# A change to a kernel

A Trainium2 kernel in Tile. Each change is traced through the code before it is run; then its result is given, and at the end why.

## The inputs

From the reference program:

~~~python
kernel_name = 'mk_prb_d1_jaxref_r4_92c536'
~~~

The reference program's inputs, by name, type and shape:

~~~text
L0_attn_x: float32 [4, 1024, 256]
L0_attn_W_qkv: float32 [256, 768]
L0_attn_b_qkv: float32 [768]
L0_attn_W_out: float32 [256, 256]
L0_attn_b_out: float32 [256]
L0_ffn_w_gate: float32 [16, 256]
L0_ffn_w1_e: float32 [16, 128, 256]
L0_ffn_w3_e: float32 [16, 128, 256]
L0_ffn_w2_e: float32 [16, 256, 128]
L0_ffn_w1_s: float32 [256, 256]
L0_ffn_w3_s: float32 [256, 256]
L0_ffn_w2_s: float32 [256, 256]
~~~

## The kernel

This version passes the check below. Parts that the changes do not touch are left out, as marked.

~~~python
from contextlib import ExitStack
import concourse.bass as bass
import concourse.tile as tile
from concourse import mybir
from concourse.masks import make_identity
from concourse._compat import with_exitstack
F32 = mybir.dt.float32
I32 = mybir.dt.int32
AF = mybir.ActivationFunctionType
ALU = mybir.AluOpType
AX = mybir.AxisListType
PSUM = bass.MemoryType.PSUM
P = 128
B, T, C = 4, 1024, 256
H, DH = 16, 16
NC_ = C // P
TT = T // P
NT = B * TT
NG = H // 4
E, F = 16, 128
FS = 256
G, EG = 4, 4
TOPK_G, TOPK = 2, 4
VS = DH + 1
VW = H * VS + 16
HALF = 512
QT = 4
SL = 256
R = SL // P
PAIRS = (NT * P * TOPK // P + E - 1 + R - 1) // R
TILES = PAIRS * R
SLOTS = TILES * P
WE = 2 * NC_ * F + C
STEPS = B * NG * 2 * TT
PROJECT = 29
ROUTE_FROM = 9
PUT_FROM = 33
TILES_FROM = 98
SHARED_FROM = 10
SHARED_FIRST = 9
RELOAD_AT = 110
GET_AHEAD = 3
FILL_FROM, FILLS = 9, 8
FFN_AHEAD = 3
# ... lines 45 to 63 left out
):
    nc = tc.nc
    xf = x.rearrange("b t c -> (b t) c")
    outf = out.rearrange("b t c -> (b t) c")
    keep = ctx.enter_context(tc.tile_pool(name="keep", bufs=1))
    dram = ctx.enter_context(tc.tile_pool(name="dram", bufs=1, space=bass.MemoryType.DRAM))
    banks = ctx.enter_context(tc.tile_pool(name="banks", bufs=8, space=PSUM))
    k = Kit(tc, banks)
    k.ident = keep.tile([P, P], F32, name="ident")
    make_identity(nc, k.ident)
    power = keep.tile([P, QT], F32, name="power")
    nc.gpsimd.memset(power, -0.5)
    k.slot_i = keep.tile([P, NT, TOPK], I32, name="slot_i")
    k.wk = keep.tile([P, NT, TOPK], F32, name="wk")
    k.tile_e = keep.tile([P, TILES], I32, name="tile_e")
    wqkv_sb = keep.tile([P, NC_, 3 * C + E], F32, name="wqkv_sb")
    bqk_sb = keep.tile([P, 2 * C], F32, name="bqk_sb")
    bv_sb = keep.tile([P, NC_], F32, name="bv_sb")
    wout_sb = keep.tile([P, NC_, C], F32, name="wout_sb")
    cos_sb = keep.tile([P, TT, DH], F32, name="cos_sb")
    sin_sb = keep.tile([P, TT, DH], F32, name="sin_sb")
    k.bo_sb = keep.tile([P, C], F32, name="bo_sb")
    k.w1s_sb = keep.tile([P, NC_, FS], F32, name="w1s_sb")
    k.w3s_sb = keep.tile([P, NC_, FS], F32, name="w3s_sb")
    k.w2s_sb = keep.tile([P, FS // P, C], F32, name="w2s_sb")
    k.xnd = dram.tile([NT * P, C], F32, name="xnd")
    k.xnTd = dram.tile([B, P, NC_, T], F32, name="xnTd")
    k.xs = dram.tile([SLOTS, C], F32, name="xs")
    k.ys = dram.tile([SLOTS, C], F32, name="ys")
    k.we = dram.tile([E * P, WE], F32, name="we")
    k.acc = dram.tile([NT * P, C], F32, name="acc")
    k.xf, k.outf = xf, outf
    att = Attention(ctx, k, wqkv_sb, bqk_sb, bv_sb, wout_sb, cos_sb, sin_sb)
    k.xnTp = ctx.enter_context(tc.tile_pool(name="xnTp", bufs=2))
    xnT = {}
    rt = tc.tile_pool(name="rt", bufs=1, side="right")
    rt_pool = rt.__enter__()
    logits = rt_pool.tile([P, NT, E], F32, name="logits", tag="logits")
    ff = ctx.enter_context(tc.tile_pool(name="ff", bufs=2))
# ... lines 103 to 106 left out
    wg2 = keep.tile([P, NC_, 2, E], F32, name="wg2")
# ... lines 108 to 119 left out
    att.xnT = xnT = norm.xnT
# ... lines 121 to 152 left out
    def weights():
        nc.scalar.dma_start(out=k.w1s_sb, in_=w1s.rearrange("(c p) f -> p c f", p=P))
        nc.scalar.dma_start(out=k.w3s_sb, in_=w3s.rearrange("(c p) f -> p c f", p=P))
        nc.scalar.dma_start(out=k.w2s_sb, in_=w2s.rearrange("(c p) h -> p c h", p=P))
        k.sp(wout_sb, w_out.rearrange("(c p) f -> p c f", p=P))
    def fill(n):
        if n == 0:
            k.zero = ff.tile([P, QT, C], F32, name="zero", tag="st")
            nc.gpsimd.memset(k.zero, 0.0)
        i0, i1 = n * PAIRS // FILLS, (n + 1) * PAIRS // FILLS
        ins = nc.scalar.dma_start(
            out=k.xs[i0 * SL : i1 * SL, :].rearrange("(i p r) c -> p i (r c)", p=P, r=R),
            in_=k.zero[:, :R, :].rearrange("p r c -> p (r c)").unsqueeze(1).to_broadcast(
                [P, i1 - i0, R * C]
            ),
        )
        tc.keep_in_program_order(ins)
# ... lines 170 to 173 left out
    def line_up(n):
        if n < 2 * NC_:
            i, c = divmod(n, NC_)
            w = (w1, w3)[i][c * P : (c + 1) * P, :].rearrange("p (e f) -> p e f", f=F)
            to = of_e[:, :, n * F : (n + 1) * F]
        else:
            w = w2.rearrange("p (e f) -> p e f", f=C)
            to = of_e[:, :, 2 * NC_ * F :]
        nc.scalar.dma_start(out=to, in_=w)
# ... lines 183 to 191 left out
    tiles, ex = None, None
# ... lines 193 to 197 left out
        n, first = done["shared"], SHARED_FIRST * len(shared) // (NT * P // SL)
# ... lines 199 to 215 left out
                done["tiles"] = step
        return now
    def ex_pool():
        return tc.tile_pool(name="ex", bufs=2, side="right")
    def advance():
        nonlocal routing
        if routing is not None and next(routing, "end") == "end":
            routing = None
            rt.__exit__(None, None, None)
    ex = ExitStack()
    now = pieces(0)
    for step in range(STEPS):
# ... lines 228 to 232 left out
        bits = []
# ... lines 234 to 238 left out
        if step > done.get("tiles", STEPS):
            if beside.got == 0:
                ex.close()
                beside.rows = att.rows = ctx.enter_context(
                    tc.tile_pool(name="gp", bufs=4, side="right")
# ... lines 244 to 246 left out
        then = pieces(step + 1) if step + 1 < STEPS else []
# ... lines 248 to 251 left out
class Kit:
    def __init__(self, tc, banks):
        self.tc, self.nc, self.banks = tc, tc.nc, banks
        self.last_sp = self.last_exp = None
        self.ranking = self.slots_known = False
        self.summed = self.shared_rows = 0
    def pe(self, ins):
        self.tc.keep_in_program_order(ins)
    def bank(self, shape, name):
        return self.banks.tile(shape, F32, name=name, tag="b")
    def sp(self, out, in_):
        ins = self.nc.sync.dma_start(out=out, in_=in_)
        self.tc.keep_in_program_order(ins)
        self.last_sp = ins.ins
    def paced(self, ins):
        self.tc.add_manual_dep(
            ins,
            self.pace.name,
            mybir.DependencyInfo(mybir.DependencyClass.Sync, mybir.DependencyReason.DATA),
            reason="pace",
        )
    def rows(self, dram, t, n):
        return dram[t * P : (t + n) * P, :].rearrange("(t p) c -> p t c", p=P)
class Norm:
    def __init__(self, k, att, ff, keep, logits, power):
        self.k, self.nc, self.att, self.ff = k, k.nc, att, ff
        self.logits, self.power = logits, power
        self.gates = {3: (2, 3, 4, 5), 5: (6, 7)}
        self.less = keep.tile([P, NT], F32, name="less")
        self.sq = keep.tile([P, NT], F32, name="sq")
        self.x4, self.xnT, self.part, self.lg = {}, {}, {}, {}
        self.mv, self.rstd, self.off, self.scaled = {}, {}, {}, None
    def load(self, q):
        k, att = self.k, self.att
        if q < 2:
            self.x4[q] = att.one.tile([P, QT, C], F32, name=f"x4_{q}", tag=("oc", "acc")[q])
        elif q < 6:
            of = att.qT if q < 4 else att.kT
            if q % 2 == 0:
                of[1, 0] = att.three.tile(
# ... lines 292 to 294 left out
        else:
            self.x4[q] = self.ff.tile([P, QT, C], F32, name=f"x4_{q}", tag="st")
        k.sp(self.x4[q], k.rows(k.xf, q * QT, QT))
    def stats(self, q):
        nc, ff = self.nc, self.ff
        mv = self.mv[q] = ff.tile([P, QT, 2], F32, name=f"mv_{q}", tag="mv", bufs=5)
        out = []
        for i in range(QT):
            st = ff.tile([P, nc.vector.BN_STATS_DIM], F32, name=f"st_{q}_{i}", tag="bn", bufs=4)
            out.append(lambda i=i, st=st: nc.vector.bn_stats(out=st, in_=self.x4[q][:, i, :]))
            out.append(lambda i=i, st=st: nc.vector.bn_aggr(out=mv[:, i, :], in_=st))
        return out
    def power_of(self, q):
        nc, ff, mv = self.nc, self.ff, self.mv[q]
        rstd = self.rstd[q] = ff.tile([P, QT], F32, name=f"rstd_{q}", tag="rstd", bufs=8)
        keep = self.k.tc.keep_in_program_order
        keep(nc.gpsimd.tensor_scalar_add(mv[:, :, 1], mv[:, :, 1], 1e-5))
        keep(nc.gpsimd.tensor_tensor(rstd, mv[:, :, 1], self.power, ALU.pow))
    def stats_later(self):
        nc, ff = self.nc, self.ff
        other = [
            self.att.pes.tile([P, HALF], F32, name=f"other_{i}", tag="es")[:, j * C : (j + 1) * C]
# ... lines 317 to 321 left out
        def total(q, i):
            n = q * QT + i
            keep(nc.scalar.activation(
                other[n % 2], self.x4[q][:, i, :], AF.Identity, accum_out=self.less[:, n : n + 1]
            ))
        def square(q, i):
            n = q * QT + i
            keep(nc.scalar.activation(
                other[2 + n % 2], self.x4[q][:, i, :], AF.Square,
                bias=self.less[:, n : n + 1], accum_out=self.sq[:, n : n + 1],
            ))
        def mean(q):
            less = self.less[:, q * QT : (q + 1) * QT]
            keep(nc.gpsimd.tensor_scalar_mul(less, less, -1.0 / C))
        def power(q):
            if q < first:
                self.power_of(q)
                off = self.off[q] = ff.tile([P, QT], F32, name=f"off_{q}", tag="off", bufs=6)
# ... lines 340 to 345 left out
            rstd = self.rstd[q] = ff.tile([P, QT], F32, name=f"rstd_{q}", tag="rstd", bufs=8)
            keep(nc.gpsimd.tensor_tensor(rstd, sq, self.power, ALU.pow))
            off = self.off[q] = ff.tile([P, QT], F32, name=f"off_{q}", tag="off", bufs=6)
            keep(nc.gpsimd.tensor_tensor(off, self.less[:, at], rstd, ALU.mult))
        first, last = 5, NT // QT
# ... lines 351 to 360 left out
        return out, on_vector, powers
    def first(self, q):
        nc = self.nc
        for op in self.stats(q):
# ... lines 365 to 375 left out
    def scale(self, q):
        nc = self.nc
        for i in range(QT):
            x = self.x4[q][:, i, :]
            scale = nc.scalar.activation(
                x, x, AF.Identity,
                bias=self.off[q][:, i : i + 1], scale=self.rstd[q][:, i : i + 1],
            )
            if q < 4:
                self.k.tc.keep_in_program_order(scale)
    def store(self, q):
        k = self.k
        k.sp(k.rows(k.xnd, q * QT, QT), self.x4[q])
    def turn(self, q, pair):
        nc, k = self.nc, self.k
        b, hf = divmod(q, 2)
        if hf == 0 and pair == 0 and b < 2:
            self.xnT[b] = k.xnTp.tile([P, NC_, T], F32, name=f"xnT_{b}", tag="xnT")
        if pair == 0:
            if b < 2:
                self.part[q] = self.xnT[b][:, :, hf * HALF : (hf + 1) * HALF]
            else:
                self.part[q] = self.att.one.tile(
                    [P, NC_, HALF], F32, name=f"xnTq_{q}", tag=("oc", "acc")[hf]
                )
        pt = k.bank([P, NC_, 2, P], f"pt_{q}_{pair}")
# ... lines 402 to 412 left out
    def gate(self, qs):
        nc, k = self.nc, self.k
        ps = k.bank([P, HALF], f"pg_{qs[0]}")
# ... lines 416 to 425 left out
        lg = self.ff.tile([P, R, C], F32, name=f"lg_{qs[0]}", tag="y", bufs=3)
# ... lines 427 to 430 left out
        ps = k.bank([P, QT, 4, 32], f"plg_{qs[0]}")
# ... lines 432 to 444 left out
    def moves(self, step):
        k = self.k
        q = step + 3
        if q < NT // QT:
            with k.tc.issue_after(k.last_exp or k.pace):
                self.scale(q)
        if step + 2 < NT // QT:
            self.store(step + 2)
        if 4 <= step + 1 < NT // QT:
            b, hf = divmod(step + 1, 2)
            k.sp(k.xnTd[b][:, :, hf * HALF : (hf + 1) * HALF], self.part[step + 1])
    def pieces(self, step, own):
        out = []
        if step + 2 < NT // QT:
            out += [lambda: self.turn(step + 2, 0), lambda: self.turn(step + 2, 1)]
        if own:
            out.append(own.pop(0))
        if step in self.gates:
            out.append(lambda: self.gate(self.gates[step]))
        if step - 1 in self.gates:
            out.append(lambda: self.logits_of(self.gates[step - 1]))
        return out + own
def route(k, one, logits, tensor):
# ... lines 468 to 471 left out
    def tile_(shape, name, tag=None, bufs=None):
        return one.tile(shape, F32, name=name, tag=tag or name, bufs=bufs)
    with k.tc.issue_after(k.rotary):
        before = tile_([P, P], "before")
# ... lines 476 to 482 left out
        step_i = one.tile([P, ns], I32, name="step_i")
# ... lines 484 to 486 left out
        tile_i = one.tile([P, TILES], I32, name="tile_i")
# ... lines 488 to 526 left out
    def rank(dst, vals, m, tag, eng):
        for d in range(1, m):
            ge = tile_([P, NT, m - d], f"ge_{tag}_{d}", tag="ge", bufs=2)
            nc.vector.tensor_tensor(ge, vals[:, :, : m - d], vals[:, :, d:], ALU.is_ge)
            eng.tensor_tensor(dst[:, :, d:], dst[:, :, d:], ge, ALU.add)
            eng.tensor_tensor(dst[:, :, : m - d], dst[:, :, : m - d], ge, ALU.subtract)
            yield
# ... lines 534 to 540 left out
    def each(a):
        return a.rearrange("p t g -> p (t g)").unsqueeze(2).to_broadcast([P, n, EG])
# ... lines 543 to 561 left out
    def by_tile():
        ps = k.bank([P, nb, P], "per_ps")
        for b in range(nb):
            k.pe(
                nc.tensor.matmul(
                    ps[:, b, :], lhsT=flat[:, b * P : (b + 1) * P], rhs=ones, start=True, stop=True
                )
            )
        nc.scalar.copy(per, ps)
        tensor.append(add_up)
    def add_up():
        ps = k.bank([P, NT, E], "ahead")
# ... lines 574 to 599 left out
        ahead.append(slot)
    tensor.append(by_tile)
    while not ahead:
        yield
    yield
# ... lines 605 to 608 left out
    nc.vector.tensor_tensor(
        more,
        counts.unsqueeze(2).to_broadcast(shape),
        steps.unsqueeze(1).to_broadcast(shape),
        ALU.is_gt,
    )
    yield
    nte = tile_([P, E], "nte")
    nc.vector.tensor_reduce(out=nte, in_=more, axis=AX.X, op=ALU.add)
    yield
    frm = tile_([P, E], "frm")
# ... lines 620 to 626 left out
    yield
    part = tile_([P, E, E], "part", tag="ge", bufs=2)
    nc.vector.tensor_tensor(part, lower, nte.unsqueeze(1).to_broadcast([P, E, E]), ALU.mult)
    yield
    nc.vector.tensor_reduce(out=frm, in_=part, axis=AX.X, op=ALU.add)
    end = tile_([P, E], "end")
    nc.vector.tensor_tensor(end, frm, nte, ALU.add)
    nc.vector.tensor_single_scalar(frm, frm, float(P), op=ALU.mult)
    yield
    nc.vector.tensor_tensor(slot, slot, frm.unsqueeze(1).to_broadcast([P, NT, E]), ALU.add)
    yield
    def take(vals, dst):
        for i in range(TOPK):
            of = tile_([P, NT, E], f"of_{i}", tag="ge", bufs=2)
            nc.vector.scalar_tensor_tensor(of, rk, float(i), vals, ALU.is_equal, ALU.mult)
            yield
            nc.vector.tensor_reduce(out=dst[:, :, i], in_=of, axis=AX.X, op=ALU.add)
            yield
    slot_k = tile_([P, NT, TOPK], "slot_k", tag="allow")
    yield from take(slot, slot_k)
    nc.vector.tensor_copy(k.slot_i, slot_k)
    k.slots_known = True
    yield
    ended = [tile_([P, TILES], f"ended_{i}") for i in range(2)]
    nc.gpsimd.memset(ended[0], 0.0)
    for e in range(E):
        nc.vector.scalar_tensor_tensor(
            ended[(e + 1) % 2], tile_f, end[:, e : e + 1], ended[e % 2], ALU.is_ge, ALU.add
        )
        yield
# ... lines 657 to 661 left out
    wsum = tile_([P, NT], "wsum")
    nc.vector.tensor_reduce(out=wsum, in_=wk, axis=AX.X, op=ALU.add)
    nc.vector.tensor_scalar_add(wsum, wsum, 1e-6)
    yield
    nc.vector.reciprocal(wsum, wsum)
    yield
    nc.vector.tensor_tensor(wk, wk, wsum.unsqueeze(2).to_broadcast([P, NT, TOPK]), ALU.mult)
class Beside:
    def __init__(self, k, xnT, ff):
        self.k, self.nc, self.tc, self.xnT, self.ff = k, k.nc, k.tc, xnT, ff
        self.rows4, self.held, self.later = {}, [], []
        self.got = self.put_next = 0
        self.back = {1}
        self.yg = self.sum = None
    def tick(self):
        due, self.later = self.later, []
        for f in due:
            f()
    def flush(self):
        while self.later or self.held:
            if self.held:
                self.add()
            self.tick()
    def hidden(self, xT, ws, tag):
        nc, k = self.nc, self.k
        ph = k.bank([P, 2, SL], f"ph_{tag}")
        share = SL // len(ws)
        for n in range(2):
            for r, w in enumerate(ws):
                at = slice(r * share, (r + 1) * share)
                for c in range(NC_):
                    k.pe(
                        nc.tensor.matmul(
                            ph[:, n, at], lhsT=w[n][:, c, :], rhs=xT[:, c, at],
                            start=(c == 0), stop=(c == NC_ - 1),
                        )
                    )
        th = self.ff.tile([P, SL], F32, name=f"th_{tag}", tag="th")
        nc.scalar.activation(th, ph[:, 0, :], AF.Tanh, scale=0.5)
        nc.vector.scalar_tensor_tensor(th, th, 1.0, ph[:, 0, :], ALU.add, ALU.mult)
        gu = self.ff.tile([P, SL], F32, name=f"gu_{tag}", tag="gu", bufs=3)
        nc.vector.tensor_tensor(gu, th, ph[:, 1, :], ALU.mult)
        return gu
    def shared_units(self):
        units = []
        for blk in range(NT * P // SL):
            units += self.shared_block(blk)
        return units
    def shared_block(self, blk):
        k, nc = self.k, self.nc
        b, at = divmod(blk * SL, T)
        st = {"gu": []}
        def half(c, n):
            ph = k.bank([P, SL], f"ph_s{blk}_{c}_{n}")
            w = (k.w1s_sb, k.w3s_sb)[n]
            for i in range(NC_):
                k.pe(
                    nc.tensor.matmul(
                        ph, lhsT=w[:, i, c * P : (c + 1) * P],
                        rhs=self.xnT[b][:, i, at : at + SL],
                        start=(i == 0), stop=(i == NC_ - 1),
                    )
                )
            return ph
        def gate(c):
            def run():
                if c == 0:
                    st["x"] = self.ff.tile([P, R, C], F32, name=f"xb_{blk}", tag="y", bufs=3)
                    k.sp(st["x"], k.rows(k.xf, blk * R, R))
                    nc.gpsimd.tensor_tensor(
                        st["x"], st["x"], k.bo_sb.unsqueeze(1).to_broadcast([P, R, C]), ALU.add
                    )
                if at == 0 and c == 0:
                    self.want(b)
                ph = half(c, 0)
                th = st["th"] = self.ff.tile([P, SL], F32, name=f"th_s{blk}_{c}", tag="th")
                nc.scalar.activation(th, ph, AF.Tanh, scale=0.5)
                nc.vector.scalar_tensor_tensor(th, th, 1.0, ph, ALU.add, ALU.mult)
            return run
        def up(c):
            def run():
                ph = half(c, 1)
                gu = self.ff.tile([P, SL], F32, name=f"gu_s{blk}_{c}", tag="gu", bufs=3)
                nc.vector.tensor_tensor(gu, st["th"], ph, ALU.mult)
                st["gu"].append(gu)
            return run
        def last(r):
            def run():
                po = k.bank([P, C], f"pso_{blk}_{r}")
                for c in range(FS // P):
                    k.pe(
                        nc.tensor.matmul(
                            po, lhsT=st["gu"][c][:, r * P : (r + 1) * P], rhs=k.w2s_sb[:, c, :],
                            start=(c == 0), stop=(c == FS // P - 1),
                        )
                    )
                x = st["x"][:, r, :]
                nc.vector.scalar_tensor_tensor(x, po, 0.5, x, ALU.mult, ALU.add)
                if r == R - 1:
                    self.later.append(store)
            return run
        def store():
            k.sp(k.rows(k.acc, blk * R, R), st["x"])
            k.shared_rows = (blk + 1) * R
        return [gate(0), up(0), gate(1), up(1)] + [last(r) for r in range(R)]
    def want(self, b):
        for n in range(1, B):
            if n not in self.back and n <= min(b + 1, B - 2):
                self.reload(n)
    def reload(self, b):
        k = self.k
        self.back.add(b)
        self.xnT[b] = k.xnTp.tile([P, NC_, T], F32, name=f"xnTb_{b}", tag="xnT")
        k.sp(self.xnT[b], k.xnTd[b])
    def fetch(self, q):
        k = self.k
        self.rows4[q] = self.ff.tile([P, QT, C], F32, name=f"rows_{q}", tag="st")
        k.sp(self.rows4[q], k.rows(k.xnd, q * QT, QT))
    def put(self):
        k, nc, tc = self.k, self.nc, self.tc
        i = self.put_next
        self.put_next += 1
        t, kk = divmod(i, TOPK)
        q = t // QT
        if i == 0:
            self.fetch(0)
            self.fetch(1)
        elif i % (QT * TOPK) == 0 and q + 1 < NT // QT:
            self.fetch(q + 1)
        put = nc.gpsimd.indirect_dma_start(
# ... lines 792 to 797 left out
        tc.add_to_no_dep_group("put", put.ins)
        tc.declare_no_dep(put.ins, group="put", reason="rows of their own")
    def expert_units(self, ex):
        k, nc, tc = self.k, self.nc, self.tc
        got, xTs, gus = {}, {}, {}
        def load(i):
            with tc.issue_after(k.last_sp):
                xg = ex.tile([P, R, C], F32, name=f"xg_{i}", tag="xg")
                nc.sync.dma_start(
                    out=xg, in_=k.xs[i * SL : (i + 1) * SL, :].rearrange("(r p) c -> p r c", r=R)
                )
                w = ex.tile([P, R, WE], F32, name=f"w_{i}", tag="w", bufs=3)
                for r in range(R):
                    n = i * R + r
                    e = nc.sync.value_load(k.tile_e[0:1, n : n + 1], min_val=0, max_val=E - 1)
                    last = nc.sync.dma_start(out=w[:, r, :], in_=k.we[bass.ds(e * P, P), :])
            k.last_sp = last.ins
            got[i] = (xg, w)
        def turn(i):
            xg = got[i][0]
            pt = k.bank([P, NC_, R, P], f"ext_{i}")
            for c in range(NC_):
                for r in range(R):
                    k.pe(nc.tensor.transpose(pt[:, c, r, :], xg[:, r, c * P : (c + 1) * P], k.ident))
            xT = self.ff.tile([P, QT, C], F32, name=f"xT_{i}", tag="st")
            xTs[i] = xT[:, :NC_, :]
            nc.scalar.copy(xTs[i], pt.rearrange("p c r n -> p c (r n)"))
        def outer(i):
            py = k.bank([P, R, C], f"exy_{i}")
            for r in range(R):
                k.pe(
                    nc.tensor.matmul(
                        py[:, r, :], lhsT=gus[i][:, r * P : (r + 1) * P],
                        rhs=got[i][1][:, r, 2 * NC_ * F :], start=True, stop=True,
                    )
                )
            y = self.ff.tile([P, R, C], F32, name=f"y_{i}", tag="y", bufs=3)
            nc.scalar.activation(y, py, AF.Copy, scale=0.5)
            self.later.append(
                lambda: k.sp(
                    k.ys[i * SL : (i + 1) * SL, :].rearrange("(r p) c -> p r c", r=R), y
                )
            )
        def gate_and_up(i):
            gu = 2 * NC_ * F
            return [
                got[i][1][:, r, :gu].rearrange("p (n c f) -> n p c f", n=2, c=NC_) for r in range(R)
            ]
        def pair_of(i):
            def run():
                if i == 0:
                    for n in range(FFN_AHEAD - 1):
                        load(n)
                    turn(0)
                if i:
                    outer(i - 1)
                if i + FFN_AHEAD - 1 < PAIRS:
                    load(i + FFN_AHEAD - 1)
                if i + 1 < PAIRS:
                    turn(i + 1)
                gus[i] = self.hidden(xTs[i], gate_and_up(i), f"r{i}")
            return run
        return [pair_of(i) for i in range(PAIRS)] + [lambda: outer(PAIRS - 1)]
    def get(self):
        k, nc, tc = self.k, self.nc, self.tc
        if self.got == NT * TOPK:
            return
        t, kk = divmod(self.got, TOPK)
        self.got += 1
        if kk == 0:
            assert k.shared_rows > t
            self.yg = self.rows.tile([P, TOPK, C], F32, name=f"yg_{t}", tag="yg", bufs=3)
            self.sum = self.rows.tile([P, 1, C], F32, name=f"sum_{t}", tag="sum")
            k.sp(self.sum, k.rows(k.acc, t, 1))
        get = nc.gpsimd.indirect_dma_start(
            out=self.yg[:, kk, :],
# ... lines 874 to 878 left out
        self.held.append((t, kk, self.yg, self.sum))
    def add(self):
        k, nc = self.k, self.nc
        if len(self.held) <= GET_AHEAD and self.got < NT * TOPK:
            return
        if not self.held:
            return
        t, kk, yg, sm = self.held.pop(0)
        nc.vector.scalar_tensor_tensor(
            sm[:, 0, :], yg[:, kk, :], k.wk[:, t, kk : kk + 1], sm[:, 0, :], ALU.mult, ALU.add
        )
        if kk == TOPK - 1:
            to = k.acc if t >= NT - TT else k.outf
            def store():
                k.sp(k.rows(to, t, 1), sm)
                k.summed = t + 1
            self.later.append(store)
class Attention:
    def __init__(self, ctx, k, wqkv_sb, bqk_sb, bv_sb, wout_sb, cos_sb, sin_sb):
        tc = k.tc
        nc = self.nc = k.nc
        self.k = k
        self.wqkv_sb, self.bqk_sb, self.bv_sb, self.wout_sb = wqkv_sb, bqk_sb, bv_sb, wout_sb
        self.cos_sb, self.sin_sb = cos_sb, sin_sb
        one = self.one = ctx.enter_context(tc.tile_pool(name="at1", bufs=1))
        self.two = ctx.enter_context(tc.tile_pool(name="at2", bufs=2))
        self.three = ctx.enter_context(tc.tile_pool(name="at3", bufs=3))
        self.pes = ctx.enter_context(tc.tile_pool(name="at_e", bufs=10))
        self.pads = []
        for i in range(2):
            pad = one.tile([P, 2 * H, 32], F32, name=f"pad_{i}")
            nc.gpsimd.memset(pad, 0.0)
            nc.gpsimd.memset(pad[:, H:, DH : DH + 1], 1.0)
            self.pads.append(pad)
        self.mxs = []
        for i in range(3):
            mx = one.tile([P, 4, 4, 32], F32, name=f"mx_{i}")
            nc.gpsimd.memset(mx, 0.0)
            self.mxs.append(
                (mx[:, :, :, DH : DH + 1], one.tile([P, 4, 4, 1], F32, name=f"mx2_{i}"), mx)
            )
        self.mx_at = 0
        self.qT, self.kT, self.vv, self.q2, self.mx_of, self.o_tok = {}, {}, {}, {}, {}, {}
        self.av, self.accs, self.stores, self.parts = {}, {}, [], []
        self.groups = [(b, g) for b in range(B) for g in range(NG)]
        self.at = 0
        self.late, self.then = [], []
    def product(self, b, t, parts=(0, 1)):
        nc, k = self.nc, self.k
        if parts == (1,):
            self.product_v(b, t)
            return
        if t == 0:
            for gp in range(2):
                if (b, gp) in self.qT:
                    continue
                self.qT[b, gp] = self.three.tile([P, 2, T], F32, name=f"qT_{b}_{gp}", tag="qT")
                self.kT[b, gp] = self.three.tile([P, 2, T], F32, name=f"kT_{b}_{gp}", tag="kT")
            self.vv[b] = self.two.tile([P, TT, VW], F32, name=f"vv_{b}", tag="vv")
            ones = self.vv[b][:, :, : H * VS].rearrange("p t (h d) -> p t h d", d=VS)
            nc.gpsimd.memset(ones[:, :, :, DH:], 1.0)
            nc.gpsimd.memset(self.vv[b][:, :, H * VS :], 1.0)
        pqk = k.bank([P, HALF], f"pqk_{b}_{t}")
        self.weigh(pqk, b, t, 0)
        if 1 in parts:
            pv = k.bank([P, C + E], f"pv_{b}_{t}")
            self.weigh(pv, b, t, HALF)
        if b == 0:
            qk, rot = [
                self.pes.tile([P, HALF], F32, name=f"{n}_{b}_{t}", tag="es").rearrange(
                    "p (h d) -> p h d", d=DH
                )
                for n in ("qk", "rot")
            ]
        else:
            qk, rot = [
                self.two.tile([P, 2 * H, DH], F32, name=f"{n}_{b}_{t}", tag=n, bufs=1)
                for n in ("qk", "rot")
            ]
        k.added = nc.vector.tensor_tensor(
            qk.rearrange("p h d -> p (h d)"), pqk, self.bqk_sb, ALU.add
        ).ins
        self.qk = qk, rot
        if 1 in parts:
            self.keep_v(b, t, pv)
    def weigh(self, ps, b, t, at):
        nc, k = self.nc, self.k
        w = ps.shape[-1]
        for c in range(NC_):
            k.pe(
                nc.tensor.matmul(
                    ps,
                    lhsT=self.xnT[b][:, c, t * P : (t + 1) * P],
                    rhs=self.wqkv_sb[:, c, at : at + w],
                    start=(c == 0),
                    stop=(c == NC_ - 1),
                )
            )
    def product_v(self, b, t):
        pv = self.k.bank([P, C], f"pv_{b}_{t}")
        self.weigh(pv, b, t, HALF)
        self.keep_v(b, t, pv)
    def keep_v(self, b, t, pv):
        nc = self.nc
        nc.scalar.copy(
            self.vv[b][:, t, : H * VS].rearrange("p (h d) -> p h d", d=VS)[:, :, :DH],
            pv[:, :C].rearrange("p (h d) -> p h d", d=DH),
        )
        if b == 0:
            nc.scalar.copy(self.logits[:, t, :], pv[:, C:])
    def rotate(self, b, t):
        nc, (qk, rot) = self.nc, self.qk
        hd = DH // 2
        eng = nc.vector if b == 0 and t % 2 == 0 else nc.gpsimd
        pad = self.pads[t % 2]
        for d0, s0 in ((0, hd), (hd, 0)):
            eng.tensor_tensor(
                rot[:, :, d0 : d0 + hd],
                qk[:, :, s0 : s0 + hd],
                self.sin_sb[:, t, d0 : d0 + hd].unsqueeze(1).to_broadcast([P, 2 * H, hd]),
                ALU.mult,
            )
        eng.tensor_tensor(
            qk, qk, self.cos_sb[:, t, :].unsqueeze(1).to_broadcast([P, 2 * H, DH]), ALU.mult
        )
        self.k.rotary = eng.tensor_tensor(pad[:, :, :DH], qk, rot, ALU.add).ins
    def fold(self):
        nc, k = self.nc, self.k
        ps = k.bank([P, C], "pbv")
        same = self.two.tile([P, NC_, P], F32, name="bv_same", tag="rot", bufs=1)
        nc.gpsimd.tensor_copy(same, self.bv_sb.unsqueeze(2).to_broadcast([P, NC_, P]))
        for c in range(NC_):
            k.pe(
                nc.tensor.matmul(
                    ps, lhsT=same[:, c, :], rhs=self.wout_sb[:, c, :],
                    start=(c == 0), stop=(c == NC_ - 1),
                )
            )
        nc.vector.tensor_tensor(k.bo_sb, k.bo_sb, ps, ALU.add)
    def turn_unit(self, b, t):
        nc, k = self.nc, self.k
        pad = self.pads[t % 2]
        ks = slice(t * P, (t + 1) * P)
        for dst, g0 in ((self.qT, 0), (self.kT, NG)):
            pt = k.bank([P, NG, P], f"ptr_{b}_{t}_{g0}")
            for g in range(NG):
                h = 4 * (g0 + g)
                k.pe(
                    nc.tensor.transpose(
                        pt[:, g, :], pad[:, h : h + 4, :].rearrange("p h d -> p (h d)"), k.ident
                    )
                )
            for gp in range(2):
                copy = nc.scalar.copy(dst[b, gp][:, :, ks], pt[:, 2 * gp : 2 * gp + 2, :])
                if b == 0:
                    k.tc.keep_in_program_order(copy)
    def max_one(self, b, g, s, j):
        nc, k = self.nc, self.k
        qt, hf = divmod(s, 2)
        if (b, g, qt // 4) not in self.mx_of:
            self.mx_of[b, g, qt // 4] = self.mxs[self.mx_at % 3]
            self.mx_at += 1
        ps = k.bank([P, HALF], f"pm_{b}_{g}_{s}_{j}")
        rows = slice(32 * j, 32 * j + 32)
        k.pe(
            nc.tensor.matmul(
                ps,
                lhsT=self.qT[b, g // 2][rows, g % 2, qt * P : (qt + 1) * P],
                rhs=self.kT[b, g // 2][rows, g % 2, hf * HALF : (hf + 1) * HALF],
                start=True,
                stop=True,
            )
        )
        k.pace = nc.vector.tensor_reduce(
            out=self.mx_of[b, g, qt // 4][hf][:, qt % 4, j, :],
            in_=ps,
            axis=AX.X,
            op=ALU.max,
        ).ins
    def max_off(self, b, g, qh):
        nc, k = self.nc, self.k
        first, second, mx = self.mx_of[b, g, qh]
        nc.vector.tensor_tensor(first, first, second, ALU.max)
        ps = k.bank([P, HALF], f"pmt_{b}_{g}_{qh}")
        for i in range(4):
            k.pe(
                nc.tensor.transpose(
                    ps[:, i * P : (i + 1) * P], mx[:, i].rearrange("p j d -> p (j d)"), k.ident
                )
            )
        self.q2[b, g, qh] = self.three.tile([P, HALF], F32, name=f"q2_{b}_{g}_{qh}", tag="q2")
        nc.vector.tensor_tensor(
            self.q2[b, g, qh],
            self.qT[b, g // 2][:, g % 2, qh * HALF : (qh + 1) * HALF],
            ps,
            ALU.subtract,
        )
    def exp_one(self, b, g, s, j):
        nc, k = self.nc, self.k
        qh, kc = divmod(s, TT)
        ps = k.bank([P, HALF], f"ps_{b}_{g}_{s}_{j}")
        rows = slice(32 * j, 32 * j + 32)
        k.pe(
            nc.tensor.matmul(
                ps,
                lhsT=self.kT[b, g // 2][rows, g % 2, kc * P : (kc + 1) * P],
                rhs=self.q2[b, g, qh][rows, :],
                start=True,
                stop=True,
            )
        )
        e = self.pes.tile([P, HALF], F32, name=f"es_{b}_{g}_{s}_{j}", tag="es")
        k.last_exp = nc.scalar.activation(e, ps, AF.Exp, scale=DH**-0.5).ins
        return e
    def av_part(self, half):
        nc, k = self.nc, self.k
        b, g, s, es, part = self.late[0]
        qh, kc = divmod(s, TT)
        if kc == 0 and part == 0:
            self.av[b, g, qh] = k.bank([P, HALF], f"av_{b}_{g}_{qh}")
        av = self.av[b, g, qh]
        cols = slice(0, HALF) if half == 2 else slice(half * SL, (half + 1) * SL)
        for j in range(4):
            h = 4 * g + j
            k.pe(
                nc.tensor.matmul(
                    av[32 * j : 32 * j + 32, cols],
                    lhsT=self.vv[b][:, kc, h * VS : h * VS + 32],
                    rhs=es[j][:, cols],
                    start=(kc == 0),
                    stop=(kc == TT - 1 and half > 0),
                )
            )
        self.late[0][4] += 1 + half // 2
        if self.late[0][4] < 2:
            return
        self.late.pop(0)
        if kc == TT - 1:
            oT = self.one.tile([P, HALF], F32, name=f"oT_{b}_{g}_{qh}", tag="oT")
            nc.scalar.copy(oT, av)
            self.then.append(lambda: self.normalise(b, g, qh, oT))
    def normalise(self, b, g, qh, oT):
        nc, k = self.nc, self.k
        if (b, qh) not in self.o_tok:
            self.o_tok[b, qh] = self.one.tile([P, 4, C], F32, name=f"ot_{b}_{qh}", tag=f"ot{qh}")
        ps = k.bank([P, 4, 4, 32], f"po_{b}_{g}_{qh}")
        for i in range(4):
            k.pe(
                nc.tensor.transpose(
                    ps[:, i].rearrange("p j d -> p (j d)"), oT[:, i * P : (i + 1) * P], k.ident
                )
            )
        rd = self.two.tile([P, 4, 4], F32, name=f"rd_{b}_{g}_{qh}", tag="rd")
        nc.vector.reciprocal(rd, ps[:, :, :, DH])
        nc.vector.tensor_tensor(
            self.o_tok[b, qh][:, :, g * 64 : (g + 1) * 64].rearrange("p i (j d) -> p i j d", j=4),
            ps[:, :, :, :DH],
            rd.unsqueeze(3).to_broadcast([P, 4, 4, DH]),
            ALU.mult,
        )
    def fetch_acc(self, b, qh):
        k = self.k
        t1 = b * TT + qh * 4 + 4
        assert k.shared_rows >= t1 and (b + 1 < B or k.summed >= t1)
        if b + 1 < B or qh == 0:
            self.accs[b, qh] = self.one.tile([P, 4, C], F32, name=f"acc_{b}_{qh}", tag="acc")
        else:
            self.accs[b, qh] = self.rows.tile([P, 4, C], F32, name=f"acc_{b}_{qh}", bufs=1)
        k.sp(self.accs[b, qh], k.rows(k.acc, b * TT + qh * 4, 4))
    def finish(self, b, qh):
        nc, k = self.nc, self.k
        oc = self.one.tile([P, NC_, 4, P], F32, name=f"oc_{b}_{qh}", tag="oc")
        def turn():
            for c in range(NC_):
                pt = k.bank([P, 4, P], f"pf_{b}_{qh}_{c}")
                for i in range(4):
                    k.pe(
                        nc.tensor.transpose(
                            pt[:, i, :], self.o_tok[b, qh][:, i, c * P : (c + 1) * P], k.ident
                        )
                    )
                nc.scalar.copy(oc[:, c], pt)
        acc = self.accs[b, qh]
        def product(i):
            py = k.bank([P, C], f"py_{b}_{qh}_{i}")
            for c in range(NC_):
                k.pe(
                    nc.tensor.matmul(
                        py, lhsT=oc[:, c, i, :], rhs=self.wout_sb[:, c, :],
                        start=(c == 0), stop=(c == NC_ - 1),
                    )
                )
            nc.vector.tensor_tensor(acc[:, i, :], acc[:, i, :], py, ALU.add)
            if i == 3:
                to = k.outf if b == B - 1 else k.acc
                self.stores.append(lambda: k.sp(k.rows(to, b * TT + qh * 4, 4), acc))
        return [turn] + [lambda i=i: product(i) for i in range(4)]
    def max_round(self, b, g, s):
        for j in range(4):
            self.max_one(b, g, s, j)
    def projects(self, at):
        b, r = divmod(at + B * NG * 2 * TT - PROJECT, NG * 2 * TT)
        b -= B - 1
        return (b, r // 2) if b < B and b > 0 and r < 2 * TT and r % 2 == 0 else None
    def own(self, at):
        n, s = divmod(at, 2 * TT)
        b, g = self.groups[n]
        out = []
        if n == 0 and s < 7:
            for r in (s,) if s < 6 else (6, 7):
                out.append(lambda r=r: self.max_round(b, g, TT + r))
        if at == 9:
            out.append(self.fold)
        if s == (7 if n == 0 else 2):
            out.append(lambda: self.max_off(b, g, 1))
        if s == 10 and n + 1 < len(self.groups):
            out.append(lambda: self.max_off(*self.groups[n + 1], 0))
        if s % 8 == 3 and at > 3:
            out.append(lambda: self.then.pop(0)())
        if self.projects(at):
            b1, t1 = self.projects(at)
            out.append(lambda: self.product(b1, t1, (0,)))
            out.append(lambda: self.rotate(b1, t1))
        if self.projects(at - 1):
            out.append(lambda: self.product(*self.projects(at - 1), (1,)))
        if self.projects(at - 3):
            out.append(lambda: self.turn_unit(*self.projects(at - 3)))
        if g == 0 and b > 0 and s == 5:
            self.parts = self.finish(b - 1, 1)
        last = 13 if b + 1 < B else 14
        if g == NG - 1 and s == last:
            self.parts = self.finish(b, 0)
        if self.parts:
            out.append(self.parts.pop(0))
        if at == STEPS - 1:
            out += self.parts
            self.parts = []
        return out
    def step(self, units, more, bits):
        k = self.k
        n, s = divmod(self.at, 2 * TT)
        self.at += 1
        b, g = self.groups[n]
        nxt = self.groups[n + 1] if n + 1 < len(self.groups) else None
        while self.stores:
            self.stores.pop(0)()
        bits, n_bits, hooks = list(bits), len(bits), 0
        def hook(ins):
            nonlocal hooks
            k.pace = ins
            hooks += 1
            with k.tc.issue_after(ins):
                while bits and 4 * (n_bits - len(bits)) < n_bits * hooks:
                    bits.pop(0)()
        def between():
            for unit in units:
                unit()
            if self.late and self.late[0][4]:
                self.av_part(1)
        es = [None] * 4
        for first in range(2):
            for j in range(4):
                if nxt is None:
                    if first == 0:
                        es[j] = self.exp_one(b, g, s, j)
                        hook(k.last_exp)
                elif j % 2 == first:
                    es[j] = self.exp_one(b, g, s, j)
                else:
                    self.max_one(*nxt, s, j)
                    hook(k.pace)
            if first == 0:
                between()
        if self.late:
            whole = more or nxt is None or self.late[0][2] % TT == 0
            self.av_part(2 if whole else 0)
        self.late.append([b, g, s, es, 0])
        if g == NG - 1 and s == (7 if b + 1 < B else 12):
            self.fetch_acc(b, 0)
        if g == 0 and b > 0 and s == 3:
            self.fetch_acc(b - 1, 1)
    def last_steps(self):
        b = B - 1
        self.fetch_acc(b, 1)
        while self.late:
            self.av_part(1 if self.late[0][4] else 2)
        while self.stores:
            self.stores.pop(0)()
        while self.then:
            self.then.pop(0)()
        for part in self.finish(b, 1):
            part()
        while self.stores:
            self.stores.pop(0)()
def _rope_tables():
    import numpy as np
    d = np.arange(0, DH, 2, dtype=np.float32) / np.float32(DH)
    inv = (np.float32(1.0) / np.power(np.float32(10000.0), d)).astype(np.float32)
    f = np.arange(T, dtype=np.float32)[:, None] * inv[None, :]
    c, s = np.cos(f), np.sin(f)
    return (
        np.concatenate([c, c], axis=1).astype(np.float32),
        np.concatenate([-s, s], axis=1).astype(np.float32),
    )
def kernel(**inputs):
    import numpy as np
    import concourse.bacc as bacc
    from concourse.bass_utils import run_bass_kernel_spmd
    def a(name):
        return np.asarray(inputs["L0_" + name])
    cos, sin = _rope_tables()
    given = {
        "x": a("attn_x"),
        "w_qkv": a("attn_W_qkv"),
        "b_qkv": a("attn_b_qkv"),
        "w_out": a("attn_W_out"),
        "b_out": a("attn_b_out"),
        "w_gate": a("ffn_w_gate").T,
        "w1": a("ffn_w1_e").transpose(2, 0, 1).reshape(C, E * F),
        "w3": a("ffn_w3_e").transpose(2, 0, 1).reshape(C, E * F),
        "w2": a("ffn_w2_e").transpose(2, 0, 1).reshape(F, E * C),
        "w1s": a("ffn_w1_s").T,
        "w3s": a("ffn_w3_s").T,
        "w2s": a("ffn_w2_s").T,
        "cos": cos,
        "sin": sin,
    }
    nc = bacc.Bacc("TRN2", target_bir_lowering=False, num_devices=1)
    arrays, args = {}, []
    for name, v in given.items():
        v = np.ascontiguousarray(v)
        arrays[f"in_{name}_dram"] = v
        args.append(
            nc.dram_tensor(
                f"in_{name}_dram", v.shape, mybir.dt.from_np(v.dtype), kind="ExternalInput"
            ).ap()
        )
    args.append(nc.dram_tensor("out_0_dram", (B, T, C), F32, kind="ExternalOutput").ap())
# ... lines 1317 to 1321 left out
~~~

## The check

Each version is built for the chip and then run in the instruction-level simulator with its race detector on. The run must end, and the outputs must be finite and agree with the reference within bounds. A version can fail by a data race, a semaphore race, a deadlock, NaN or inf, wrong values, a read of memory that it has not written, or a refusal by the build. The simulator fills memory that was never written with NaN and refuses most reads of bytes that still belong to an earlier tile. Tile gives a tile its slot at its first write; tiles of one tag take their slots in the order in which the code first writes them, while other ready work may be reordered; a deadlock over slots is found when the kernel is built. The race detector takes semaphore waits and drains, with what follows from them, as order. Queue order serves between TensorE's matmuls and transposes, except in the row-tile case below; on another engine it does not order a compute instruction's write after an earlier compute instruction's read, whatever the distance. It also counts as data races, when nothing orders them, two engines on one PSUM bank and 32-partition quadrant, reads included; two matmuls from different row tiles of one tiling mode into one bank and quadrant; and two Pool instructions in which different Q7 cores both read or both write the same 16 partitions, the cores being counted from each operand's start partition. A wait on an engine's compute instruction covers its earlier compute instructions. Most reads of SBUF or PSUM bytes last written under another tensor's name are refused, padding included.

## Change 1, to the kernel above

~~~diff
--- before.py
+++ after.py
@@ -1113,7 +1113,9 @@
         if self.late[0][4] < 2:
             return
         self.late.pop(0)
-        if kc == TT - 1:
+        if (b, g, s) == (B - 1, NG - 1, 2 * TT - 1):
+            self.last_av = av
+        elif kc == TT - 1:
             oT = self.one.tile([P, HALF], F32, name=f"oT_{b}_{g}_{qh}", tag="oT")
             nc.scalar.copy(oT, av)
             self.then.append(lambda: self.normalise(b, g, qh, oT))
@@ -1170,9 +1172,46 @@
                 )
             nc.vector.tensor_tensor(acc[:, i, :], acc[:, i, :], py, ALU.add)
             if i == 3:
-                to = k.outf if b == B - 1 else k.acc
-                self.stores.append(lambda: k.sp(k.rows(to, b * TT + qh * 4, 4), acc))
+                self.stores.append(lambda: k.sp(k.rows(k.acc, b * TT + qh * 4, 4), acc))
         return [turn] + [lambda i=i: product(i) for i in range(4)]
+    def turn_chunk(self, qh, c, tiles=range(4)):
+        nc, k = self.nc, self.k
+        n = len(tiles)
+        if tiles[0] == 0:
+            self.oc = self.one.tile([P, NC_, 4, P], F32, name=f"oc_{qh}_{c}", tag="oc")
+        pt = k.bank([P, n, P], f"pf_{qh}_{c}_{tiles[0]}")
+        for i in range(n):
+            k.pe(
+                nc.tensor.transpose(
+                    pt[:, i, :],
+                    self.o_tok[B - 1, qh][:, tiles[i], c * P : (c + 1) * P],
+                    k.ident,
+                )
+            )
+        nc.scalar.copy(self.oc[:, c, tiles[0] : tiles[0] + n, :], pt)
+    def add_chunk(self, qh, c, pairs=range(2)):
+        nc, k = self.nc, self.k
+        if c == 0 and qh == 0 and 0 in pairs:
+            self.first = k.xnTp.tile([P, NC_, T], F32, name="first", tag="xnT").rearrange(
+                "p c (t n) -> p c t n", t=4
+            )
+        acc = self.first[:, qh] if c == 0 else self.accs[B - 1, qh]
+        for pr in pairs:
+            py = k.bank([P, 2, C], f"pyl_{qh}_{c}_{pr}")
+            for i in range(2):
+                k.pe(
+                    nc.tensor.matmul(
+                        py[:, i, :], lhsT=self.oc[:, c, 2 * pr + i, :],
+                        rhs=self.wout_sb[:, c, :], start=True, stop=True,
+                    )
+                )
+            part = acc[:, 2 * pr : 2 * pr + 2, :]
+            if c == 0:
+                nc.scalar.copy(part, py)
+            else:
+                nc.vector.tensor_tensor(part, part, py, ALU.add)
+                t0 = (B - 1) * TT + qh * 4 + 2 * pr
+                self.stores.append(lambda t0=t0, part=part: k.sp(k.rows(k.outf, t0, 2), part))
     def max_round(self, b, g, s):
         for j in range(4):
             self.max_one(b, g, s, j)
@@ -1205,24 +1244,38 @@
             out.append(lambda: self.turn_unit(*self.projects(at - 3)))
         if g == 0 and b > 0 and s == 5:
             self.parts = self.finish(b - 1, 1)
-        last = 13 if b + 1 < B else 14
-        if g == NG - 1 and s == last:
-            self.parts = self.finish(b, 0)
+        if b + 1 < B:
+            if g == NG - 1 and s == 13:
+                self.parts = self.finish(b, 0)
+        else:
+            turn = {(2, 7): (0, 0), (2, 12): (1, 0), (3, 12): (0, 1)}
+            add = {(2, 8): (0, 0, (0,)), (2, 9): (0, 0, (1,)), (2, 13): (1, 0, (0,)),
+                   (2, 14): (1, 0, (1,)), (3, 13): (0, 1, (0,)), (3, 14): (0, 1, (1,))}
+            if (g, s) in turn:
+                out.append(lambda: self.turn_chunk(*turn[g, s]))
+            if (g, s) in add:
+                out.append(lambda: self.add_chunk(*add[g, s]))
         if self.parts:
             out.append(self.parts.pop(0))
-        if at == STEPS - 1:
-            out += self.parts
-            self.parts = []
         return out
     def step(self, units, more, bits):
-        k = self.k
+        nc, k = self.nc, self.k
         n, s = divmod(self.at, 2 * TT)
         self.at += 1
         b, g = self.groups[n]
         nxt = self.groups[n + 1] if n + 1 < len(self.groups) else None
         while self.stores:
             self.stores.pop(0)()
-        bits, n_bits, hooks = list(bits), len(bits), 0
+        bits = list(bits)
+        if (b, g) == (B - 1, NG - 1) and 4 <= s < 8:
+            qh, pr = divmod(s - 4, 2)
+            def early():
+                part = self.accs[b, qh][:, 2 * pr : 2 * pr + 2, :]
+                nc.vector.tensor_tensor(
+                    part, part, self.first[:, qh, 2 * pr : 2 * pr + 2, :], ALU.add
+                )
+            bits.append(early)
+        n_bits, hooks = len(bits), 0
         def hook(ins):
             nonlocal hooks
             k.pace = ins
@@ -1253,22 +1306,47 @@
             whole = more or nxt is None or self.late[0][2] % TT == 0
             self.av_part(2 if whole else 0)
         self.late.append([b, g, s, es, 0])
-        if g == NG - 1 and s == (7 if b + 1 < B else 12):
+        if g == NG - 1 and b + 1 < B and s == 7:
             self.fetch_acc(b, 0)
+        if g == NG - 1 and b + 1 == B and s in (0, 1):
+            self.fetch_acc(b, s)
         if g == 0 and b > 0 and s == 3:
             self.fetch_acc(b - 1, 1)
     def last_steps(self):
-        b = B - 1
-        self.fetch_acc(b, 1)
+        nc, k = self.nc, self.k
+        b, g, qh = B - 1, NG - 1, 1
         while self.late:
             self.av_part(1 if self.late[0][4] else 2)
         while self.stores:
             self.stores.pop(0)()
-        while self.then:
-            self.then.pop(0)()
-        for part in self.finish(b, 1):
-            part()
-        while self.stores:
+        assert not self.then
+        oT = self.one.tile([P, HALF], F32, name="oT_last", tag="oT")
+        nc.scalar.copy(oT[:, :SL], self.last_av[:, :SL])
+        nc.vector.tensor_copy(oT[:, SL:], self.last_av[:, SL:])
+        for pr in range(2):
+            ps = k.bank([P, 2, 4, 32], f"po_last_{pr}")
+            for i in range(2):
+                k.pe(
+                    nc.tensor.transpose(
+                        ps[:, i].rearrange("p j d -> p (j d)"),
+                        oT[:, (2 * pr + i) * P : (2 * pr + i + 1) * P],
+                        k.ident,
+                    )
+                )
+            rd = self.two.tile([P, 2, 4], F32, name=f"rd_last_{pr}", tag="rd")
+            nc.vector.reciprocal(rd, ps[:, :, :, DH])
+            nc.vector.tensor_tensor(
+                self.o_tok[b, qh][:, 2 * pr : 2 * pr + 2, g * 64 : (g + 1) * 64].rearrange(
+                    "p i (j d) -> p i j d", j=4
+                ),
+                ps[:, :, :, :DH],
+                rd.unsqueeze(3).to_broadcast([P, 2, 4, DH]),
+                ALU.mult,
+            )
+        for pr in range(2):
+            self.turn_chunk(qh, 1, range(2 * pr, 2 * pr + 2))
+        for pr in range(2):
+            self.add_chunk(qh, 1, (pr,))
             self.stores.pop(0)()
 def _rope_tables():
     import numpy as np
~~~

### Trace

**Step 1. The hunks.**
- `av_part`: for (3, 3, 15) the bank `av` is kept as `self.last_av`, with no `oT` copy and no entry in `then`.
- `finish`: its store always goes to `k.acc`.
- `turn_chunk`: a new function with tag "oc" (pool `one`, one slot), a bank `pt`, and a scalar copy.
- `add_chunk`: a new tile `first` in `k.xnTp` tag "xnT" (two slots), banks `pyl`, and adds into `accs[3, qh]`.
- `own`: for b = 3, `finish` is replaced by tables of turns and adds, and the flush at `STEPS - 1` is removed.
- `step`: `early` is appended to `bits` at group (3, 3), s = 4 to 7.
- The fetches for b = 3 move from s = 12 and from `last_steps` to s = 0 and 1.
- `last_steps`: a hand-written tail with `oT_last`, two `po_last` banks, `rd_last`, and half turns and adds.

**Step 2. Does `finish` with `k.acc` still serve every caller?** The callers left are `finish(b - 1, 1)` at g = 0, b = 1..3, and `finish(b, 0)` under `b + 1 < B`. The largest batch passed is 2, so the old `k.outf` branch is not needed there. Batch 3 is stored by `add_chunk` to `k.outf`.

**Step 3. Is each column of `o_tok` ready at its turn?** A group's qh = 0 ends with entry s = 7, whose products finish in step 8 or in `between` of step 9. Its `normalise` is popped at s = 11. The qh = 1 half is popped at s = 3 of the next group.
- Turn (2, 7) reads `o_tok[3, 0]` columns 0:128, from g = 0 and 1; the latter was popped at (1, 11).
- Turn (2, 12) reads `o_tok[3, 1]` columns 0:128; the last write was popped at (2, 3).
- Turn (3, 12) reads `o_tok[3, 0]` columns 128:256, from g = 2 and 3; the latter was popped at (3, 11). In the last group `nxt is None` makes `whole` true, so entry 7 ends in step 8.

Every turn comes after its writes.

**Step 4. Is `then` empty at `assert not self.then`?** Group (3, 2) qh = 1 enters `then` in step 0 of group 15 and leaves at s = 3. Group (3, 3) qh = 0 enters at step 8 and leaves at 11. The last entry is (3, 3, 15), appended at the end of step 255 and handled by `av_part(2)` in `last_steps`, where the new `if` takes it and sets `last_av`. Nothing remains, so the assert holds.

**Step 5. The "oc" slot.** `finish(2, 1)` turns at (0, 5) and its products end at s = 9. `oc_0_0` is written at (2, 7) and read at 8 and 9. `oc_1_0` is written at 12 and read at 13 and 14. `oc_0_1` is written at (3, 12) and read at 13 and 14. `oc_1_1` comes in the tail. Only chunk `c` of each is written and only `oc[:, c, ...]` is read, so the unwritten half is never touched. In the tail `range(2, 4)` has `tiles[0] == 2`, which keeps the same tile. Each earlier tile's readers are issued before the next first write, so there is no cycle.

**Step 6. `first` in tag "xnT": shape, slot and order.** [P, 2, 1024] becomes [P, 2, 4, 256]; `first[:, qh]` is [P, 4, 256], and a part is [P, 2, 256], equal to `py`. It is made at (2, 8), step 232. Printed users of the tag are `xnT_0`, `xnT_1` and `reload`. Products for b = 3 run at steps 157 to 172 (157 + 227 = 384 = 6·64). By then the batch 2 tile has served its projection. Its shared blocks precede the batch 3 ones in `shared_units`, and every `get` asserts `shared_rows > t`. A slot can therefore fall free without waiting on anything later. When batch 3 is reloaded is partly left out.

The four parts are written at (2, 8), (2, 9), (2, 13) and (2, 14). `early` reads (qh, pr) = (0,0), (0,1), (1,0), (1,1) at (3, 4..7). All are written before, under that name.

**Step 7. Does every `early` run?** In the last group `hook` is called four times, since `first == 0` alone issues `exp_one`. At the fourth, `4 * popped < 4 * n_bits` drains the list. `n_bits` is taken after the append. The closures use `b`, `qh` and `pr`, which do not change within the step.

**Step 8. The earlier fetches.** `fetch_acc(3, 0)` runs at step 240 and `fetch_acc(3, 1)` at 241. Tag "acc" last held `accs[2, 1]`, stored at the start of (3, 0, 10), long before. `accs[3, 1]` uses `self.rows`, set before the first `get`.

The assert now asks `k.summed >= 28` at step 240 and 32 at 241; it was 28 at step 252 and 32 after all steps. The pace of `get` and `add` sits in left-out lines. There are 128 gets and 73 expert units from `TILES_FROM = 98`. One unit a step would end near 171, and two gets a step would end near 235. That fits, but it is an estimate; the printed lines do not decide the assert. Where it holds, the stores to `k.acc` precede the loads in program order, and Tile tracks the rows.

**Step 9. Sum and stores for batch 3.** `accs[3, qh]` gains chunk 0 at (3, 4..7). Chunk 1 for qh = 0 comes at 13 and 14, with stores issued at the start of 14 and 15. Chunk 1 for qh = 1 comes in the tail, and each `add_chunk` appends one store that is popped at once. Rows t0 = 24, 26, 28, 30 with two tiles each cover 24 to 31. Each contribution is added once.

**Step 10. PSUM in the new pieces.** `py` is 2·256·4 = 2048 bytes, one bank. Its two matmuls are each `start=True, stop=True` on disjoint columns. The second clears the first's bits but not its data, as the Trainium skill's PSUM page states, and neither continues accumulating. `pt` is 2048 or 1024 bytes and `po_last` 1024.

**Step 11. Two engines on `last_av`.** `nc.scalar.copy` and `nc.vector.tensor_copy` read the same bank and quadrants, and reads against reads collide by that same page. Tile's bank tracker serialises same-bank pairs of two engines within one tensor, so the second waits. Different columns do not escape that rule. The bank is fully written: four j times 32 partitions, 512 columns.

**Step 12. The rest of the tail.** `oT_last` takes the slot freed after the (3, 11) normalise. Pair 0 reads columns 0:256 and pair 1 reads 256:512, both written. `rd_last` [P, 2, 4] fits the [P, 4, 4] tag with two slots. The multiply has one PSUM tensor, [P, 2, 4, 16] throughout. The turns then read columns 128:256 of `o_tok[3, 1]`: g = 2 from (3, 3), g = 3 from just above. Vector and scalar operands are all SBUF or PSUM and start at partition 0; GpSimd gets no new instruction.

**Step 13. Weighing.** No fault follows from the printed lines. The riskiest access is the paired read of `last_av`, closed by bank-level dependencies. What stays open is the `summed` assert at steps 240 and 241, whose pacing is not printed; if it failed, the build would stop. The forecast is a pass.

Verdict before the run: it passes the check (chance of passing: 77 in 100).

### Result

The version passed the check. It also gave the right result on a Trainium2 chip.

## Why change 1 passed

A near version read memory that it had not written, or went out of bounds:

~~~text
RuntimeError: Attempt to read data for sbuf tensor first_15255 (id: 1860) accessed memory that's potentially conflicting with
  - xnTb_3_6809 (line 774, id: 829)
~~~

From that version to this one:

~~~diff
--- before.py
+++ after.py
@@ -1192,5 +1192,5 @@
     def add_chunk(self, qh, c, pairs=range(2)):
         nc, k = self.nc, self.k
-        if c == 0 and qh == 0:
+        if c == 0 and qh == 0 and 0 in pairs:
             self.first = k.xnTp.tile([P, NC_, T], F32, name="first", tag="xnT").rearrange(
                 "p c (t n) -> p c t n", t=4
~~~

The place most easily broken is `first`. Its four parts are filled by four calls of `add_chunk`: (2, 8) `(0, 0, (0,))`, (2, 9) `(0, 0, (1,))`, (2, 13) and (2, 14). `early` then reads all four through `self.first` in group (3, 3), s = 4 to 7. The guard `if c == 0 and qh == 0 and 0 in pairs:` makes the tile once, at (2, 8).

In the near version the guard lacks `0 in pairs`, so the call at (2, 9) also has c = 0 and qh = 0 and binds `self.first` to a second tile. The part for qh = 0, pr = 0 stays in the abandoned first tile, and `early` at s = 4 reads it from the second, which never received it.

The two `first` tiles would take both slots of tag "xnT", so the second likely landed where batch 3's reload lay. The message agrees: a read of `first_15255` conflicts with `xnTb_3_6809`. It does not name the reading instruction; `early` at s = 4 is the likely one.

The deciding rule is the check's: most reads of SBUF or PSUM bytes last written under another tensor's name are refused. The message shows it.

The trace in hindsight. Step 6 decides it: it lists the four writes and the four reads of `first` and places its creation at (2, 8). It does not quote `0 in pairs`, the term that stops a second creation at (2, 9), so the risk is closed only in part; step 13 names `last_av` as the riskiest access instead.

Step 6 is false in "every `get` asserts": the assert stands under `if kk == 0:`, so one get in four makes it.

Step 8 left the `summed` assert at steps 240 and 241 open, resting on left-out pacing and a guess of two gets a step; the successful build settles it. Step 6 also left batch 3's reload open; the pass shows no slot deadlock.

To carry over. When a function that allocates a tile is split into several calls by an index, check that its guard fires on one call only, so every part later read was written into that same tile.
